# A change to a kernel

A Trainium2 kernel in raw Bass. Each change is traced through the code before it is run; then its result is given, and at the end why.

## The inputs

The reference program's inputs, by name, type and shape:

~~~text
x: float32 [16, 128, 512]
ctx_1024: float32 [16, 128, 256]
fside_BxSx2_0: float32 [16, 128, 2]
L0_xattn_Wq: float32 [512, 512]
L0_xattn_Wkv: float32 [256, 1024]
L0_xattn_Wout: float32 [512, 512]
L0_xattn_bout: float32 [512]
L0_ffn_gate_w: float32 [16, 512]
L0_ffn_bias: float32 [16]
L0_ffn_shared_w1: float32 [352, 512]
L0_ffn_shared_w3: float32 [352, 512]
L0_ffn_shared_w2: float32 [512, 352]
L0_ffn_w1: float32 [16, 352, 512]
L0_ffn_w3: float32 [16, 352, 512]
L0_ffn_w2: float32 [16, 512, 352]
~~~

## The kernel

This version passes the check below. Parts that the changes do not touch are left out, as marked.

~~~python
from contextlib import ExitStack
from math import pi
import concourse.bass as bass
from concourse import mybir
F32 = mybir.dt.float32
F16 = mybir.dt.float16
U32 = mybir.dt.uint32
I32 = mybir.dt.int32
ACT = mybir.ActivationFunctionType
ALU = mybir.AluOpType
AX_X = mybir.AxisListType.X
P = 128
B = 16
DIM, CTX_DIM = 512, 256
KC, KCC = DIM // P, CTX_DIM // P
HEADS, HD = 32, 16
PAIRS = HEADS // 2
STACK = 4 * HD
VW = HD + 1
CH = 4
NCH = HEADS // CH
HALF = HEADS // 2
RING = 4
GOT = 4
EARLY = 10
PLACED = 8
ROT = HD // 2
E, TOPK = 16, 2
INNER = 352
W13 = 2 * INNER
ICH = [(0, P), (P, P), (2 * P, INNER - 2 * P)]
T = B * P
GROUPS = B * TOPK
TILES = (T * TOPK) // P + E - 1
EPS = 1e-5
SCALE = HD ** -0.5
W_SCALE = 2.0 ** 8
ROUND = float(3 << 22)
class TileSems:
    def __init__(self, sem, stage, first, rows):
        self.first = first
# ... lines 42 to 54 left out
def build(nc, x, ctxT, pos, wq, wkv, wo, bout, gateT, gbias, s13, s2, e13, e2, out):
    with ExitStack() as stack:
        def sb(name, shape, dt=F32):
            return stack.enter_context(nc.sbuf_tensor(name, shape, dt))
        def ps(name, shape, dt=F32):
            return stack.enter_context(nc.psum_tensor(name, shape, dt))
        def sem(name):
            return stack.enter_context(nc.semaphore(name))
        xn2_dram = nc.dram_tensor("xn2_dram", [T, 2 * DIM], F16, kind="Internal").ap()
        y_dram = nc.dram_tensor("y_dram", [TILES * P, DIM], F32, kind="Internal").ap()
# ... lines 65 to 77 left out
        before = sb("before", [P, P], F16)
# ... lines 79 to 94 left out
        select = used_twice_too[:, 0:4 * DIM].bitcast(F16).rearrange("p (h t) -> p h t", t=P)
        kT = used_twice_too[:, 4 * DIM:8 * DIM].bitcast(F16).rearrange("p (m a t) -> p m a t", a=2, t=P)
        qT = used_twice_too[:, 8 * DIM:10 * DIM].bitcast(F16).rearrange("p (m t) -> p m t", t=P)
        vhi = sb("vhi", [P, 2, HEADS, VW], F16)
        vlo = sb("vlo", [P, 2, HEADS, VW], F16)
        rowmax = sb("rowmax", [P, HEADS])
        negmax = sb("negmax", [P, P], F16)
        negmaxT = sb("negmaxT", [P, P], F16)
        prob = sb("prob", [P, RING, CH * P])
        phi = sb("phi", [P, RING, CH * P], F16)
        plo = sb("plo", [P, RING, CH * P], F16)
        recip = sb("recip", [P, HALF])
        attn = sb("attn", [P, DIM])
        attnT = sb("attnT", [P, 2, KC, P], F16)
        xn2 = sb("xn2", [P, 2, DIM])
        xn2T = sb("xn2T", [P, KC, P])
# ... lines 111 to 131 left out
        token_no = sb("token_no", [P, GROUPS])
        row_no = sb("row_no", [P, P])
        row_is = prob[:].rearrange("p r n -> p (r n)").bitcast(F16).rearrange("p (g t) -> p g t", t=P)
        number_at = phi[:].rearrange("p r n -> p (r n)")[:, 0:GROUPS * TILES].rearrange("p (g t) -> p g t", t=TILES)
        tile_no = sb("tile_no", [P, TILES])
        tile_cmp = sb("tile_cmp", [P, TILES, E])
        tile_expert = sb("tile_expert", [P, TILES])
# ... lines 139 to 169 left out
        p_tr = ps("p_tr", [P, KC, P])
        p_qk = ps("p_qk", [P, 2 * DIM])
        p_v = ps("p_v", [P, DIM])
        p_st32 = ps("p_st", [P, 512])
        p_st = p_st32[:].bitcast(F16).rearrange("p (n t) -> p n t", t=P)
        p_sc = [ps(f"p_sc{n}", [P, CH * P]) for n in range(2)]
        p_pv = ps("p_pv", [P, 512])
        pv = p_pv[:, 0:HALF * VW].rearrange("p (h d) -> p h d", d=VW)
        p_xT = p_tr[:].rearrange("p c t -> p (c t)").bitcast(F16).rearrange("p (a c t) -> p a c t", a=2, t=P)
        p_g, p_u, p_hT = p_qk[:, 0:INNER], p_qk[:, DIM:DIM + INNER], p_v[:, 0:len(ICH) * P]
        p_y = p_sc
# ... lines 181 to 186 left out
        cleared = sem("cleared"); ident_ready = sem("ident_ready"); consts = sem("consts"); zeroed = sem("zeroed")
        trig = sem("trig"); sines = sem("sines"); rot_setup = sem("rot_setup"); tables_ready = sem("tables_ready"); w_bout = sem("w_bout");
        ln1_step = sem("ln1_step"); rstd1_ready = sem("rstd1_ready")
        xnT_done = sem("xnT_done"); xnT_hi = sem("xnT_hi"); xnT_lo = sem("xnT_lo")
        q_done = sem("q_done"); k_done = sem("k_done"); v_done = sem("v_done")
        q_ready = sem("q_ready"); k_ready = sem("k_ready"); vhi_ready = sem("vhi_ready"); vlo_ready = sem("vlo_ready")
        swapped = sem("swapped"); rot_step = sem("rot_step")
        hi_ready = sem("hi_ready"); lo_ready = sem("lo_ready"); parts_ready = sem("parts_ready")
        bias_added = sem("bias_added")
        st_done = sem("st_done"); qT_ready = sem("qT_ready"); kT_ready = [sem(f"kT_ready{g}") for g in range(2)]
        scored = sem("scored"); max_ready = sem("max_ready"); neg_step = sem("neg_step")
        negT_done = sem("negT_done"); negT_ready = sem("negT_ready")
        shifted = sem("shifted"); exp_ready = sem("exp_ready")
        phi_ready = sem("phi_ready"); plo_ready = sem("plo_ready")
        pv_done = sem("pv_done"); recip_ready = sem("recip_ready"); attn_ready = sem("attn_ready")
        attnT_done = sem("attnT_done"); attnT_hi = sem("attnT_hi"); attnT_lo = sem("attnT_lo")
        wo_done = sem("wo_done"); ln2_step = sem("ln2_step"); rstd2_ready = sem("rstd2_ready")
        xn2T_done = sem("xn2T_done"); xn2T_ready = sem("xn2T_ready")
        xn2_hi = sem("xn2_hi"); xn2_lo = sem("xn2_lo")
# ... lines 206 to 224 left out
        x_t = x.rearrange("b p d -> p b d")
        out_t = out.rearrange("b p d -> p b d")
        block = stack.enter_context(nc.Block())
        def later(b, n):
            return not isinstance(b, int) or b >= n
        def pipeline(body, eng, first, last, loop_from, loops, ahead=()):
            def step(b, par):
                def on(d, part, *args):
                    if isinstance(b, int) and b + d == 0 and part in ahead:
                        return
                    if not isinstance(b, int) or 0 <= b + d < B:
                        part(b + d, (par + d) % 2, *args)
                body(b, on)
            for b in range(first, loop_from):
                step(b, b % 2)
            with eng.Fori(0, loops) as r:
                for u in range(2):
                    step(r * 2 + (loop_from + u), (loop_from + u) % 2)
            for b in range(loop_from + 2 * loops, last + 1):
                step(b, b % 2)
# ... lines 245 to 292 left out
        def split_no(n):
            return n - (EARLY - 2)
# ... lines 295 to 324 left out
            def step(b, on):
                on(4, load_ctx)
                if isinstance(b, int) and b == B:
                    sp.wait_ge(xn2_stored, 3 * 16)
                    for n in range(2):
                        sp.dma_start(xe[:, n].rearrange("p a d -> p (a d)"), xn2_dram[n * P:(n + 1) * P]).then_inc(early.xe_loaded[n], 16)
                on(-1, store_xn2)
# ... lines 332 to 396 left out
        def _(pe):
            def transpose_rows(rows, done):
                for c in range(KC):
                    mm = pe.transpose(p_tr[:, c, :], rows[:, c * P:(c + 1) * P], ident[:])
                mm.then_inc(done, 1)
# ... lines 402 to 408 left out
            PARTS = [(0, 0), (0, 1), (1, 0)]
            def product(to, rows, w, c, last):
                for r_part, w_part in PARTS:
                    mm = pe.matmul(to, rows[:, r_part, c, :], w[:, w_part, c, :],
                                   start=(c == 0 and r_part + w_part == 0), stop=(c == last and r_part == 1))
                return mm
# ... lines 415 to 434 left out
            def project_v(b, par, c):
                if c == 0:
                    pe.wait_ge(ctx_lo, b + 1)
                    if later(b, 2):
                        pe.wait_ge(ln2_step, b * 5 - 9)
                    elif later(b, 1):
                        pe.wait_ge(vlo_ready, b)
                mm = product(p_v[:], ctx16[:, par], wkv16[:, :, :, DIM:2 * DIM], c, KCC - 1)
                if c == KCC - 1:
                    mm.then_inc(v_done, 1)
# ... lines 445 to 473 left out
                                   kT[:, pair].rearrange("p a t -> p (a t)"), start=True, stop=True)
                mm.then_inc(scored, 1)
            def negmax_transpose(b, par):
                pe.wait_ge(neg_step, b * 2 + 2)
                pe.wait_ge(kT_ready[1], b * 2 + 2)
                pe.transpose(p_st[:, 0, :], negmax[:], ident16[:]).then_inc(negT_done, 1)
            def shifted_scores(b, par, c):
                if c == 0:
                    pe.wait_ge(negT_ready, b + 1)
                if c >= 2:
                    pe.wait_ge(exp_ready, b * NCH + c - 1)
                for n in range(CH):
                    h = CH * c + n
                    to = p_sc[c % 2][:, n * P:(n + 1) * P]
                    pe.matmul(to, kT[:, h // 2, h % 2, :], qT[:, h // 2, :], start=True, stop=False)
                    mm = pe.matmul(to, select[:, h, :], negmaxT[:], start=False, stop=True)
                mm.then_inc(shifted, 1)
            def weigh_values(b, par, c):
                if c == 0:
                    pe.wait_ge(vlo_ready, b + 1)
                    if later(b, 1):
                        pe.wait_ge(attn_ready, b * 2)
                if c == NCH // 2:
                    pe.wait_ge(attn_ready, b * 2 + 1)
                pe.wait_ge(plo_ready, b * NCH + c + 1)
                for n in range(CH):
                    h = CH * c + n
                    to = pv[:, h % HALF, :]
                    w_hi, w_lo = (t[:, c % RING, n * P:(n + 1) * P] for t in (phi, plo))
                    pe.matmul(to, w_hi, vhi[:, par, h, :], start=True, stop=False)
                    pe.matmul(to, w_hi, vlo[:, par, h, :], start=False, stop=False)
                    mm = pe.matmul(to, w_lo, vhi[:, par, h, :], start=False, stop=True)
                mm.then_inc(pv_done, 1)
            def attn_transpose(b, par):
                pe.wait_ge(attn_ready, b * 2 + 2)
                last_xn = B if isinstance(b, int) and b + 3 > B else b + 3
                pe.wait_ge(xnT_lo, last_xn)
                if isinstance(b, int) and b + 3 > B:
                    pe.wait_ge(logits_kept, b)
                transpose_rows(attn, attnT_done)
            def project_out(b, par, c):
                if c == 0:
                    pe.wait_ge(attnT_lo, b + 1)
                    if not later(b, 1):
                        pe.wait_ge(w_lo, KCC + 2 * KC)
                    last_v = B if isinstance(b, int) and b + 2 > B else b + 2
                    pe.wait_ge(vlo_ready, last_v)
                    if isinstance(b, int) and b + 2 > B:
                        pe.wait_ge(ln2_step, b * 5 - 4)
                mm = product(p_v[:], attnT, wo16, c, KC - 1)
                if c == KC - 1:
                    mm.then_inc(wo_done, 1)
            def xn2_transpose(b, par):
                pe.wait_ge(ln2_step, b * 5 + 5)
                pe.wait_ge(attnT_lo, b + 1)
                transpose_rows(xn2[:, par], xn2T_done)
            def gate_logits(b, par):
                pe.wait_ge(xn2T_ready, b + 1)
                for c in range(KC):
                    mm = pe.matmul(p_tr[:, 0, 0:E], xn2T[:, c, :], gate_sb[:, c, :], start=(c == 0), stop=(c == KC - 1))
                mm.then_inc(gate_done, 1)
            pe.wait_ge(ident_ready, 1)
            xn_transpose(0, 0)
            def step(b, on):
                if isinstance(b, int) and b == 0:
                    pe.wait_ge(w_late, 2 * 16)
                    pe.wait_ge(consts, 1)
                on(-1, attn_transpose)
                on(2, project_k, 0)
                on(0, negmax_transpose)
                on(2, project_k, 1)
                on(0, shifted_scores, 0)
                on(0, shifted_scores, 1)
                on(-1, project_out, 0)
                on(0, shifted_scores, 2)
                on(-1, project_out, 1)
                on(-1, project_out, 2)
                on(-1, project_out, 3)
                on(0, weigh_values, 0)
                on(0, shifted_scores, 3)
                on(0, weigh_values, 1)
                on(0, shifted_scores, 4)
                on(0, shifted_scores, 5)
                on(1, project_v, 0)
                on(0, shifted_scores, 6)
                on(0, shifted_scores, 7)
                on(1, stack_transpose, 0)
                on(0, weigh_values, 2)
                on(1, project_v, 1)
                on(-1, xn2_transpose)
                on(1, stack_transpose, 1)
                on(0, weigh_values, 3)
                on(-1, gate_logits)
                on(2, xn_transpose)
                on(1, stack_transpose, 2)
                on(1, scores, 0)
                on(1, scores, 1)
                on(0, weigh_values, 4)
                on(0, weigh_values, 5)
                on(0, weigh_values, 6)
                on(1, stack_transpose, 3)
                on(0, weigh_values, 7)
                on(1, scores, 2)
                on(2, project_q, 0)
                on(1, scores, 3)
                on(2, project_q, 1)
                on(1, scores, 4)
                on(2, project_q, 2)
                on(1, scores, 5)
                on(1, scores, 6)
                on(2, project_q, 3)
                on(1, scores, 7)
# ... lines 586 to 672 left out
        def _(act):
# ... lines 674 to 684 left out
            def k_copy(b, par):
                act.wait_ge(k_done, b + 1)
                if later(b, 1):
                    act.wait_ge(rot_step, b * 2 - 1)
                    act.wait_ge(swapped, b * 2)
                act.activation(qk[:, DIM:2 * DIM], p_qk[:, DIM:2 * DIM], ACT.Copy, scale=1 / W_SCALE).then_inc(k_ready, 1)
            def vhi_copy(b, par):
                act.wait_ge(v_done, b + 1)
                if later(b, 2):
                    act.wait_ge(pv_done, b * NCH - NCH)
                act.activation(vhi[:, par, :, 0:HD], p_v[:].rearrange("p (h d) -> p h d", d=HD), ACT.Copy, scale=1 / W_SCALE).then_inc(vhi_ready, 1)
            def hi_copy(b, par):
                act.wait_ge(rot_step, b * 2 + 2)
                if later(b, 1):
                    act.wait_ge(st_done, b * 4)
                act.copy(parts[:, :, 0:HD], rot[:].rearrange("p (h d) -> p h d", d=HD)).then_inc(hi_ready, 1)
# ... lines 701 to 710 left out
            def exp(b, par, c):
                act.wait_ge(shifted, b * NCH + c + 1)
                if later(b, 1) or c >= RING:
                    act.wait_ge(plo_ready, b * NCH + c + 1 - RING)
                act.activation(prob[:, c % RING, :], p_sc[c % 2][:], ACT.Exp, scale=SCALE).then_inc(exp_ready, 1)
            def attnT_copy(b, par):
                act.wait_ge(attnT_done, b + 1)
                if later(b, 1):
                    act.wait_ge(wo_done, b)
                act.copy(attnT[:, 0], p_tr[:]).then_inc(attnT_hi, 1)
            def xn2T_copy(b, par):
                act.wait_ge(xn2T_done, b + 1)
                act.copy(xn2T[:], p_tr[:]).then_inc(xn2T_ready, 1)
# ... lines 724 to 740 left out
            def split_shared():
                act.wait_ge(w_shared, 3 * 16)
                act.wait_ge(shifted, B * NCH)
                for c in (0, 2, 1, 3):
                    act.activation(split["shared"][0][:, 0, c], w13[:, 0, c], ACT.Copy, scale=W_SCALE).then_inc(hi13, 1)
                for c, (i, k) in enumerate(ICH):
                    act.activation(split["shared"][1][0:k, 0, c], w2[0:k, 0, c], ACT.Copy, scale=W_SCALE).then_inc(hi2, 1)
# ... lines 748 to 758 left out
            def step(b, on):
                on(0, exp, 1)
                on(0, exp, 2)
                on(1, hi_copy)
                on(0, exp, 3)
                on(0, exp, 4)
                on(0, exp, 5)
                on(0, exp, 6)
                on(1, qT_copy, 0)
                on(-1, xn2_high)
                on(-1, xn2T_copy)
                on(0, exp, 7)
                on(-1, keep_logits)
                on(1, vhi_copy)
                on(2, xnT_copy)
                on(1, qT_copy, 1)
                on(3, ctx_high)
                on(2, k_copy)
                on(1, kT_copy)
                on(2, q_copy)
                on(0, attnT_copy)
                on(1, exp, 0)
                if isinstance(b, int) and b == B - 1:
                    split_shared()
                if isinstance(b, int) and b == -2:
                    weights_high(wo16, wo_in, KC, w_o)
# ... lines 785 to 839 left out
        def _(dve):
# ... lines 841 to 852 left out
            def row(b):
                return stream[:, bass.ds(b, 1), :].rearrange("p o d -> p (o d)")
# ... lines 855 to 873 left out
            def xnT_low(b, par):
                dve.wait_ge(xnT_hi, b + 1)
                dve.tensor_tensor(xnT[:, 1], p_tr[:], xnT[:, 0], ALU.subtract).then_inc(xnT_lo, 1)
            def attnT_low(b, par):
                dve.wait_ge(attnT_hi, b + 1)
                dve.tensor_tensor(attnT[:, 1], p_tr[:], attnT[:, 0], ALU.subtract).then_inc(attnT_lo, 1)
            def weights_low(to, rows, chunks, before_them):
                for c in range(chunks):
                    dve.wait_ge(w_hi, before_them + c + 1)
                    dve.scalar_tensor_tensor(to[:, 1, c], rows[:, c], W_SCALE, to[:, 0, c], ALU.mult, ALU.subtract).then_inc(w_lo, 1)
            def residual(b, par):
                dve.wait_ge(wo_done, b + 1)
                dve.wait_ge(bias_added, b + 1)
                dve.scalar_tensor_tensor(row(b), p_v[:], 1 / W_SCALE, row(b), ALU.mult, ALU.add).then_inc(ln2_step, 1)
            def vlo_make(b, par):
                dve.wait_ge(vhi_ready, b + 1)
                dve.scalar_tensor_tensor(vlo[:, par, :, 0:HD], p_v[:].rearrange("p (h d) -> p h d", d=HD), 1 / W_SCALE,
                                         vhi[:, par, :, 0:HD], ALU.mult, ALU.subtract).then_inc(vlo_ready, 1)
            def rotate_cos(b, par):
                dve.wait_ge(q_ready, b + 1)
                dve.wait_ge(k_ready, b + 1)
                if later(b, 1):
                    dve.wait_ge(lo_ready, b)
                c = cos_t[:, bass.ds(b, 1), :].broadcast_to([P, 2 * HEADS, HD])
                dve.tensor_tensor(rot[:].rearrange("p (h d) -> p h d", d=HD), qk[:].rearrange("p (h d) -> p h d", d=HD), c, ALU.mult).then_inc(rot_step, 1)
# ... lines 899 to 913 left out
            def row_max(b, par, c):
                dve.wait_ge(scored, b * NCH + c + 1)
                if c == 0 and later(b, 1):
                    dve.wait_ge(neg_step, b * 2)
                dve.tensor_reduce(rowmax[:, CH * c:CH * c + CH], p_sc[c % 2][:].rearrange("p (h t) -> p h t", t=P),
                                  AX_X, ALU.max).then_inc(max_ready, 1)
            def neg_max(b, par):
                dve.wait_ge(max_ready, b * NCH + NCH)
                if later(b, 1):
                    dve.wait_ge(negT_done, b)
                dve.tensor_scalar(negmax[:, 0:HEADS], rowmax[:], -1.0, None, ALU.mult).then_inc(neg_step, 1)
                dve.wait_ge(neg_step, b * 2 + 1)
                dve.scalar_tensor_tensor(negmax[:, HEADS:2 * HEADS], rowmax[:], -1.0, negmax[:, 0:HEADS],
                                         ALU.mult, ALU.subtract).then_inc(neg_step, 1)
            def neg_copy(b, par):
                dve.wait_ge(negT_done, b + 1)
                if later(b, 1):
                    dve.wait_ge(shifted, b * NCH)
                dve.tensor_copy(negmaxT[:], p_st[:, 0, :]).then_inc(negT_ready, 1)
            def phi_make(b, par, c):
                dve.wait_ge(exp_ready, b * NCH + c + 1)
                if later(b, 1) or c >= RING:
                    dve.wait_ge(pv_done, b * NCH + c + 1 - RING)
                dve.tensor_copy(phi[:, c % RING, :], prob[:, c % RING, :]).then_inc(phi_ready, 1)
            def normalise(b, par, half):
                dve.wait_ge(pv_done, b * NCH + (half + 1) * (NCH // 2))
                if half:
                    dve.wait_ge(attn_ready, b * 2 + 1)
                elif later(b, 1):
                    dve.wait_ge(attnT_done, b)
                dve.reciprocal(recip[:], pv[:, :, HD]).then_inc(recip_ready, 1)
                dve.wait_ge(recip_ready, b * 2 + half + 1)
                to = attn[:].rearrange("p (h d) -> p h d", d=HD)[:, half * HALF:(half + 1) * HALF, :]
                dve.tensor_tensor(to, pv[:, :, 0:HD], recip[:].rearrange("p (h o) -> p h o", o=1).broadcast_to([P, HALF, HD]),
                                  ALU.mult).then_inc(attn_ready, 1)
            def w2_low(to, par, c):
                k = ICH[c][1]
                dve.scalar_tensor_tensor(to[1][0:k, 1, c], w2[0:k, par, c], W_SCALE, to[1][0:k, 0, c],
                                         ALU.mult, ALU.subtract).then_inc(lo2, 1)
            def w13_low(to, par, c):
                dve.scalar_tensor_tensor(to[0][:, 1, c], w13[:, par, c], W_SCALE, to[0][:, 0, c],
                                         ALU.mult, ALU.subtract).then_inc(lo13_dve, 1)
            def split_shared():
                dve.wait_ge(w_shared, 3 * 16)
                for c, at in ((2, 2), (1, 3), (3, 4)):
                    dve.wait_ge(hi13, at)
                    w13_low(split["shared"], 0, c)
                for c in range(len(ICH)):
                    dve.wait_ge(hi2, c + 1)
                    w2_low(split["shared"], 0, c)
# ... lines 964 to 969 left out
            dve.memset(negmax[:].bitcast(F32), 0.0)
            dve.memset(hidden[:], 0.0)
            dve.memset(used_twice_too[:, 4 * DIM:8 * DIM], 0.0)
            dve.memset(vhi[:], 1.0)
            dve.memset(vlo[:], 0.0).then_inc(zeroed, 1)
            dve.wait_ge(pos_loaded, 16)
            half = ROT // 2
            for p in range(2):
# ... lines 978 to 997 left out
            dve.wait_ge(tables_ready, 1)
            def step(b, on):
                on(0, kT_copy)
                on(-1, normalise, 0)
                on(-1, phi_make, 7)
                on(0, vlo_make)
                on(0, row_max, 0)
                on(1, xnT_low)
                on(0, row_max, 1)
                on(0, row_max, 2)
                on(-1, normalise, 1)
                on(0, row_max, 3)
                on(0, row_max, 4)
                on(0, row_max, 5)
                on(0, row_max, 6)
                on(0, row_max, 7)
                on(0, neg_max)
                on(0, neg_copy)
                on(-1, attnT_low)
                if isinstance(b, int) and b == B - 0:
                    split_shared()
                on(1, rotate_cos)
                on(0, phi_make, 0)
                on(1, rotate_add)
                on(0, phi_make, 1)
                on(0, phi_make, 2)
                on(2, ln1_norm)
                on(-1, residual)
                on(3, ln1_stats)
                on(-1, ln2_stats)
                on(1, parts_double)
                on(0, phi_make, 3)
                on(0, phi_make, 4)
                on(-1, ln2_norm)
                on(0, phi_make, 5)
                on(0, phi_make, 6)
                if isinstance(b, int) and b == -2:
                    weights_low(wo16, wo_in, KC, KCC + KC)
            pipeline(step, dve, -3, B, 3, (B - 6) // 2, ahead=[ln1_stats, ln1_norm, xnT_low])
# ... lines 1037 to 1166 left out
        def _(pool):
# ... lines 1168 to 1170 left out
            def rstd1_make(b, par):
                rstd(ln1_step, b * 4 + 3, rstd1, mv1, rstd1_ready)
# ... lines 1173 to 1191 left out
            pool.memset(before[:], 1.0).then_inc(cleared, 1)
            pool.memset(select, 0.0).then_inc(cleared, 1)
            pool.memset(ones16[:], 1.0).then_inc(cleared, 1)
            pool.memset(ye[:, 0], 0.0).then_inc(cleared, 1)
            pool.memset(one_e[:], 1.0).then_inc(cleared, 1)
            pool.iota(row_no[:], [[1, P]], base=0, channel_multiplier=0, allow_small_or_imprecise_dtypes=True).then_inc(cleared, 1)
            pool.iota(token_no[:], [[P, B], [0, TOPK]], base=0, channel_multiplier=1, allow_small_or_imprecise_dtypes=True).then_inc(cleared, 1)
            pool.iota(expert_no[:], [[1, E]], base=0, channel_multiplier=0, allow_small_or_imprecise_dtypes=True).then_inc(cleared, 1)
            pool.iota(tile_no[:], [[1, TILES]], base=0, channel_multiplier=0, allow_small_or_imprecise_dtypes=True).then_inc(cleared, 1)
            pool.wait_ge(cleared, 15)
            pool.affine_select(out=before[:], in_=before[:], compare_op=ALU.is_gt, fill=0.0, base=0,
                               pattern=[[1, P]], channel_multiplier=-1).then_inc(cleared, 1)
            for a in range(2):
                pool.wait_ge(cleared, 16 + a)
                rows = select[32 * a:32 * a + HEADS]
                pool.affine_select(out=rows, in_=rows, compare_op=ALU.not_equal, fill=1.0, base=0,
                                   pattern=[[-1, HEADS], [0, P]], channel_multiplier=1).then_inc(cleared, 1)
            pool.wait_ge(cleared, 18)
            pool.nop().then_inc(consts, 1)
            def row(b):
                return stream[:, bass.ds(b, 1), :].rearrange("p o d -> p (o d)")
# ... lines 1213 to 1226 left out
            def lo_make(b, par):
                pool.wait_ge(hi_ready, b + 1)
                pool.tensor_tensor(parts[:, :, HD:2 * HD], rot[:].rearrange("p (h d) -> p h d", d=HD), parts[:, :, 0:HD],
                                   ALU.subtract).then_inc(lo_ready, 1)
            def plo_make(b, par, c):
                pool.wait_ge(phi_ready, b * NCH + c + 1)
                if later(b, 1) or c >= RING:
                    pool.wait_ge(pv_done, b * NCH + c + 1 - RING)
                pool.tensor_tensor(plo[:, c % RING, :], prob[:, c % RING, :], phi[:, c % RING, :], ALU.subtract).then_inc(plo_ready, 1)
            pool.wait_ge(tables_ready, 1)
            def w13_low(to, par, number):
                pool.wait_ge(hi13, number * KC - (KC - 1))
                if later(number, 2):
                    pool.wait_ge(lo13_pool, number - 1)
                pool.tensor_tensor(scaled, w13[:, par, 0], w_scale[:].broadcast_to([P, W13]), ALU.mult).then_inc(w13_scaled, 1)
                pool.wait_ge(w13_scaled, number)
                pool.tensor_tensor(to[0][:, 1, 0], scaled, to[0][:, 0, 0], ALU.subtract).then_inc(lo13_pool, 1)
            def split_shared():
                pool.wait_ge(rot_step, 2 * B)
                w13_low(split["shared"], 0, 1)
# ... lines 1247 to 1249 left out
            pool.wait_ge(w_bout, 16)
            def step(b, on):
                on(2, lo_make)
                on(1, plo_make, 2)
                on(0, rstd2_make)
                on(1, plo_make, 3)
                on(1, plo_make, 4)
                on(1, plo_make, 5)
                on(1, plo_make, 6)
                on(1, plo_make, 7)
                on(1, bias_add)
                on(-1, xn2_low)
                on(4, ctx_low)
                on(3, rotate_swapped)
                on(4, rstd1_make)
                on(2, plo_make, 0)
                on(2, plo_make, 1)
                if isinstance(b, int) and b == B - 1:
                    split_shared()
            pipeline(step, pool, -4, B, 1, (B - 5) // 2, ahead=[rstd1_make, ctx_low])
# ... lines 1270 to 1298 left out
def kernel(**inputs):
# ... lines 1300 to 1302 left out
    def turned(a):
        return np.ascontiguousarray(np.swapaxes(np.asarray(a), -1, -2))
# ... lines 1305 to 1318 left out
    args = {k: nc.dram_tensor(k, v.shape, mybir.dt.from_np(v.dtype), kind="ExternalInput").ap() for k, v in arrays.items()}
    out = nc.dram_tensor("out", (B, P, DIM), F32, kind="ExternalOutput").ap()
# ... lines 1321 to 1324 left out
~~~

## The check

Each version is built for the chip and then run in the instruction-level simulator with its race detector on. The run must end, and the outputs must be finite and agree with the reference within bounds. A version can fail by a data race, a semaphore race, a deadlock, NaN or inf, wrong values, a read of memory that it has not written, or a refusal by the build. The simulator fills memory that was never written with NaN and refuses most reads of bytes that still belong to an earlier tile.

## Change 1, to the kernel above

~~~diff
--- before.py
+++ after.py
@@ -16,7 +16,6 @@
 HEADS, HD = 32, 16
 PAIRS = HEADS // 2
 STACK = 4 * HD
-VW = HD + 1
 CH = 4
 NCH = HEADS // CH
 HALF = HEADS // 2
@@ -95,16 +94,15 @@
         select = used_twice_too[:, 0:4 * DIM].bitcast(F16).rearrange("p (h t) -> p h t", t=P)
         kT = used_twice_too[:, 4 * DIM:8 * DIM].bitcast(F16).rearrange("p (m a t) -> p m a t", a=2, t=P)
         qT = used_twice_too[:, 8 * DIM:10 * DIM].bitcast(F16).rearrange("p (m t) -> p m t", t=P)
-        vhi = sb("vhi", [P, 2, HEADS, VW], F16)
-        vlo = sb("vlo", [P, 2, HEADS, VW], F16)
-        rowmax = sb("rowmax", [P, HEADS])
+        vpad = sb("vpad", [P, 2, HEADS, 2 * HD])
+        head_row = sb("head_row", [P, 4, 2 * HD])
+        spread_to = sb("spread_to", [P, 2, P])
         negmax = sb("negmax", [P, P], F16)
         negmaxT = sb("negmaxT", [P, P], F16)
         prob = sb("prob", [P, RING, CH * P])
-        phi = sb("phi", [P, RING, CH * P], F16)
-        plo = sb("plo", [P, RING, CH * P], F16)
-        recip = sb("recip", [P, HALF])
-        attn = sb("attn", [P, DIM])
+        recip = sb("recip", [P, P])
+        summed_v = sb("summed_v", [P, 2, 2 * P])
+        attn = sb("attn", [P, 2, 2 * P])
         attnT = sb("attnT", [P, 2, KC, P], F16)
         xn2 = sb("xn2", [P, 2, DIM])
         xn2T = sb("xn2T", [P, KC, P])
@@ -132,7 +130,7 @@
         token_no = sb("token_no", [P, GROUPS])
         row_no = sb("row_no", [P, P])
         row_is = prob[:].rearrange("p r n -> p (r n)").bitcast(F16).rearrange("p (g t) -> p g t", t=P)
-        number_at = phi[:].rearrange("p r n -> p (r n)")[:, 0:GROUPS * TILES].rearrange("p (g t) -> p g t", t=TILES)
+        number_at = vpad[:].rearrange("p b h d -> p (b h d)").bitcast(F16)[:, 0:GROUPS * TILES].rearrange("p (g t) -> p g t", t=TILES)
         tile_no = sb("tile_no", [P, TILES])
         tile_cmp = sb("tile_cmp", [P, TILES, E])
         tile_expert = sb("tile_expert", [P, TILES])
@@ -174,7 +172,7 @@
         p_st = p_st32[:].bitcast(F16).rearrange("p (n t) -> p n t", t=P)
         p_sc = [ps(f"p_sc{n}", [P, CH * P]) for n in range(2)]
         p_pv = ps("p_pv", [P, 512])
-        pv = p_pv[:, 0:HALF * VW].rearrange("p (h d) -> p h d", d=VW)
+        pv_sum = p_pv[:, 2 * P:3 * P]
         p_xT = p_tr[:].rearrange("p c t -> p (c t)").bitcast(F16).rearrange("p (a c t) -> p a c t", a=2, t=P)
         p_g, p_u, p_hT = p_qk[:, 0:INNER], p_qk[:, DIM:DIM + INNER], p_v[:, 0:len(ICH) * P]
         p_y = p_sc
@@ -189,17 +187,16 @@
         ln1_step = sem("ln1_step"); rstd1_ready = sem("rstd1_ready")
         xnT_done = sem("xnT_done"); xnT_hi = sem("xnT_hi"); xnT_lo = sem("xnT_lo")
         q_done = sem("q_done"); k_done = sem("k_done"); v_done = sem("v_done")
-        q_ready = sem("q_ready"); k_ready = sem("k_ready"); vhi_ready = sem("vhi_ready"); vlo_ready = sem("vlo_ready")
+        q_ready = sem("q_ready"); k_ready = sem("k_ready"); v_ready = sem("v_ready")
         swapped = sem("swapped"); rot_step = sem("rot_step")
         hi_ready = sem("hi_ready"); lo_ready = sem("lo_ready"); parts_ready = sem("parts_ready")
         bias_added = sem("bias_added")
         st_done = sem("st_done"); qT_ready = sem("qT_ready"); kT_ready = [sem(f"kT_ready{g}") for g in range(2)]
-        scored = sem("scored"); max_ready = sem("max_ready"); neg_step = sem("neg_step")
+        scored = sem("scored"); max_ready = sem("max_ready")
         negT_done = sem("negT_done"); negT_ready = sem("negT_ready")
         shifted = sem("shifted"); exp_ready = sem("exp_ready")
-        phi_ready = sem("phi_ready"); plo_ready = sem("plo_ready")
-        pv_done = sem("pv_done"); recip_ready = sem("recip_ready"); attn_ready = sem("attn_ready")
-        attnT_done = sem("attnT_done"); attnT_hi = sem("attnT_hi"); attnT_lo = sem("attnT_lo")
+        pv_done = sem("pv_done"); summed_v_kept = sem("summed_v_kept"); recip_ready = sem("recip_ready"); spread_done = sem("spread_done"); attn_ready = sem("attn_ready")
+        attnT_hi = sem("attnT_hi"); attnT_lo = sem("attnT_lo")
         wo_done = sem("wo_done"); ln2_step = sem("ln2_step"); rstd2_ready = sem("rstd2_ready")
         xn2T_done = sem("xn2T_done"); xn2T_ready = sem("xn2T_ready")
         xn2_hi = sem("xn2_hi"); xn2_lo = sem("xn2_lo")
@@ -225,6 +222,11 @@
         x_t = x.rearrange("b p d -> p b d")
         out_t = out.rearrange("b p d -> p b d")
         block = stack.enter_context(nc.Block())
+        def head(c, n):
+            return 2 * CH * (c // 2) + 2 * n + c % 2
+        v_part = vpad[:].rearrange("p b (m a) d -> p b m (a d)", a=2)
+        v_part = bass.AP(v_part.tensor, v_part.offset, [v_part.ap[0], [HEADS * 2 * HD, 2], [4 * HD, PAIRS], [3 * HD, 2], [1, HD]])
+        attn_rows = attn[:].rearrange("p a n -> p (a n)").rearrange("p (c t) -> p c t", t=P)
         def later(b, n):
             return not isinstance(b, int) or b >= n
         def pipeline(body, eng, first, last, loop_from, loops, ahead=()):
@@ -438,7 +440,7 @@
                     if later(b, 2):
                         pe.wait_ge(ln2_step, b * 5 - 9)
                     elif later(b, 1):
-                        pe.wait_ge(vlo_ready, b)
+                        pe.wait_ge(v_ready, b)
                 mm = product(p_v[:], ctx16[:, par], wkv16[:, :, :, DIM:2 * DIM], c, KCC - 1)
                 if c == KCC - 1:
                     mm.then_inc(v_done, 1)
@@ -474,7 +476,7 @@
                                    kT[:, pair].rearrange("p a t -> p (a t)"), start=True, stop=True)
                 mm.then_inc(scored, 1)
             def negmax_transpose(b, par):
-                pe.wait_ge(neg_step, b * 2 + 2)
+                pe.wait_ge(max_ready, b * NCH + NCH)
                 pe.wait_ge(kT_ready[1], b * 2 + 2)
                 pe.transpose(p_st[:, 0, :], negmax[:], ident16[:]).then_inc(negT_done, 1)
             def shifted_scores(b, par, c):
@@ -483,41 +485,41 @@
                 if c >= 2:
                     pe.wait_ge(exp_ready, b * NCH + c - 1)
                 for n in range(CH):
-                    h = CH * c + n
+                    h = head(c, n)
                     to = p_sc[c % 2][:, n * P:(n + 1) * P]
                     pe.matmul(to, kT[:, h // 2, h % 2, :], qT[:, h // 2, :], start=True, stop=False)
                     mm = pe.matmul(to, select[:, h, :], negmaxT[:], start=False, stop=True)
                 mm.then_inc(shifted, 1)
             def weigh_values(b, par, c):
                 if c == 0:
-                    pe.wait_ge(vlo_ready, b + 1)
+                    pe.wait_ge(v_ready, b + 1)
                     if later(b, 1):
                         pe.wait_ge(attn_ready, b * 2)
                 if c == NCH // 2:
                     pe.wait_ge(attn_ready, b * 2 + 1)
-                pe.wait_ge(plo_ready, b * NCH + c + 1)
+                pe.wait_ge(exp_ready, b * NCH + c + 1)
+                first, last = c % 4 == 0, c % 4 == 3
+                block = slice(c % 4 // 2 * P, (c % 4 // 2 + 1) * P)
                 for n in range(CH):
-                    h = CH * c + n
-                    to = pv[:, h % HALF, :]
-                    w_hi, w_lo = (t[:, c % RING, n * P:(n + 1) * P] for t in (phi, plo))
-                    pe.matmul(to, w_hi, vhi[:, par, h, :], start=True, stop=False)
-                    pe.matmul(to, w_hi, vlo[:, par, h, :], start=False, stop=False)
-                    mm = pe.matmul(to, w_lo, vhi[:, par, h, :], start=False, stop=True)
+                    pe.matmul(p_pv[2 * HD * n:2 * HD * (n + 1), block], vpad[:, par, head(c, n), :], prob[:, c % RING, n * P:(n + 1) * P],
+                              start=first, stop=c % 2 == 1, skip_group_check=True)
+                for n in range(CH):
+                    mm = pe.matmul(pv_sum[2 * HD * n:2 * HD * (n + 1), :], head_row[:, c % 4, :], prob[:, c % RING, n * P:(n + 1) * P],
+                                   start=False, stop=last, skip_group_check=True)
                 mm.then_inc(pv_done, 1)
-            def attn_transpose(b, par):
-                pe.wait_ge(attn_ready, b * 2 + 2)
-                last_xn = B if isinstance(b, int) and b + 3 > B else b + 3
-                pe.wait_ge(xnT_lo, last_xn)
-                if isinstance(b, int) and b + 3 > B:
-                    pe.wait_ge(logits_kept, b)
-                transpose_rows(attn, attnT_done)
+            def spread_recip(b, par, half):
+                pe.wait_ge(summed_v_kept, b * 2 + half + 1)
+                pe.wait_ge(recip_ready, b * 2 + half + 1)
+                for n in range(2):
+                    mm = pe.matmul(p_pv[:, n * P:(n + 1) * P], spread_to[:, n, :], recip[:], start=True, stop=True)
+                mm.then_inc(spread_done, 1)
             def project_out(b, par, c):
                 if c == 0:
                     pe.wait_ge(attnT_lo, b + 1)
                     if not later(b, 1):
                         pe.wait_ge(w_lo, KCC + 2 * KC)
                     last_v = B if isinstance(b, int) and b + 2 > B else b + 2
-                    pe.wait_ge(vlo_ready, last_v)
+                    pe.wait_ge(v_ready, last_v)
                     if isinstance(b, int) and b + 2 > B:
                         pe.wait_ge(ln2_step, b * 5 - 4)
                 mm = product(p_v[:], attnT, wo16, c, KC - 1)
@@ -525,7 +527,8 @@
                     mm.then_inc(wo_done, 1)
             def xn2_transpose(b, par):
                 pe.wait_ge(ln2_step, b * 5 + 5)
-                pe.wait_ge(attnT_lo, b + 1)
+                last_xn = B if isinstance(b, int) and b + 3 > B else b + 3
+                pe.wait_ge(xnT_lo, last_xn)
                 transpose_rows(xn2[:, par], xn2T_done)
             def gate_logits(b, par):
                 pe.wait_ge(xn2T_ready, b + 1)
@@ -538,7 +541,6 @@
                 if isinstance(b, int) and b == 0:
                     pe.wait_ge(w_late, 2 * 16)
                     pe.wait_ge(consts, 1)
-                on(-1, attn_transpose)
                 on(2, project_k, 0)
                 on(0, negmax_transpose)
                 on(2, project_k, 1)
@@ -564,6 +566,7 @@
                 on(1, stack_transpose, 1)
                 on(0, weigh_values, 3)
                 on(-1, gate_logits)
+                on(0, spread_recip, 0)
                 on(2, xn_transpose)
                 on(1, stack_transpose, 2)
                 on(1, scores, 0)
@@ -577,6 +580,7 @@
                 on(2, project_q, 0)
                 on(1, scores, 3)
                 on(2, project_q, 1)
+                on(0, spread_recip, 1)
                 on(1, scores, 4)
                 on(2, project_q, 2)
                 on(1, scores, 5)
@@ -688,11 +692,11 @@
                     act.wait_ge(rot_step, b * 2 - 1)
                     act.wait_ge(swapped, b * 2)
                 act.activation(qk[:, DIM:2 * DIM], p_qk[:, DIM:2 * DIM], ACT.Copy, scale=1 / W_SCALE).then_inc(k_ready, 1)
-            def vhi_copy(b, par):
+            def v_copy(b, par):
                 act.wait_ge(v_done, b + 1)
                 if later(b, 2):
                     act.wait_ge(pv_done, b * NCH - NCH)
-                act.activation(vhi[:, par, :, 0:HD], p_v[:].rearrange("p (h d) -> p h d", d=HD), ACT.Copy, scale=1 / W_SCALE).then_inc(vhi_ready, 1)
+                act.activation(v_part[:, par], p_v[:].rearrange("p (m a d) -> p m a d", a=2, d=HD), ACT.Copy, scale=1 / W_SCALE).then_inc(v_ready, 1)
             def hi_copy(b, par):
                 act.wait_ge(rot_step, b * 2 + 2)
                 if later(b, 1):
@@ -711,13 +715,18 @@
             def exp(b, par, c):
                 act.wait_ge(shifted, b * NCH + c + 1)
                 if later(b, 1) or c >= RING:
-                    act.wait_ge(plo_ready, b * NCH + c + 1 - RING)
+                    act.wait_ge(pv_done, b * NCH + c + 1 - RING)
                 act.activation(prob[:, c % RING, :], p_sc[c % 2][:], ACT.Exp, scale=SCALE).then_inc(exp_ready, 1)
-            def attnT_copy(b, par):
-                act.wait_ge(attnT_done, b + 1)
+            def summed_v_copy(b, par, half):
+                act.wait_ge(pv_done, b * NCH + (half + 1) * (NCH // 2))
+                if later(b, 1):
+                    act.wait_ge(attn_ready, b * 2 - 1 + half)
+                act.copy(summed_v[:, half], p_pv[:, 0:2 * P]).then_inc(summed_v_kept, 1)
+            def attnT_high(b, par):
+                act.wait_ge(attn_ready, b * 2 + 2)
                 if later(b, 1):
                     act.wait_ge(wo_done, b)
-                act.copy(attnT[:, 0], p_tr[:]).then_inc(attnT_hi, 1)
+                act.copy(attnT[:, 0], attn_rows).then_inc(attnT_hi, 1)
             def xn2T_copy(b, par):
                 act.wait_ge(xn2T_done, b + 1)
                 act.copy(xn2T[:], p_tr[:]).then_inc(xn2T_ready, 1)
@@ -768,15 +777,17 @@
                 on(-1, xn2_high)
                 on(-1, xn2T_copy)
                 on(0, exp, 7)
+                on(0, summed_v_copy, 0)
                 on(-1, keep_logits)
-                on(1, vhi_copy)
+                on(1, v_copy)
                 on(2, xnT_copy)
                 on(1, qT_copy, 1)
                 on(3, ctx_high)
                 on(2, k_copy)
                 on(1, kT_copy)
+                on(0, summed_v_copy, 1)
                 on(2, q_copy)
-                on(0, attnT_copy)
+                on(0, attnT_high)
                 on(1, exp, 0)
                 if isinstance(b, int) and b == B - 1:
                     split_shared()
@@ -874,9 +885,6 @@
             def xnT_low(b, par):
                 dve.wait_ge(xnT_hi, b + 1)
                 dve.tensor_tensor(xnT[:, 1], p_tr[:], xnT[:, 0], ALU.subtract).then_inc(xnT_lo, 1)
-            def attnT_low(b, par):
-                dve.wait_ge(attnT_hi, b + 1)
-                dve.tensor_tensor(attnT[:, 1], p_tr[:], attnT[:, 0], ALU.subtract).then_inc(attnT_lo, 1)
             def weights_low(to, rows, chunks, before_them):
                 for c in range(chunks):
                     dve.wait_ge(w_hi, before_them + c + 1)
@@ -885,10 +893,6 @@
                 dve.wait_ge(wo_done, b + 1)
                 dve.wait_ge(bias_added, b + 1)
                 dve.scalar_tensor_tensor(row(b), p_v[:], 1 / W_SCALE, row(b), ALU.mult, ALU.add).then_inc(ln2_step, 1)
-            def vlo_make(b, par):
-                dve.wait_ge(vhi_ready, b + 1)
-                dve.scalar_tensor_tensor(vlo[:, par, :, 0:HD], p_v[:].rearrange("p (h d) -> p h d", d=HD), 1 / W_SCALE,
-                                         vhi[:, par, :, 0:HD], ALU.mult, ALU.subtract).then_inc(vlo_ready, 1)
             def rotate_cos(b, par):
                 dve.wait_ge(q_ready, b + 1)
                 dve.wait_ge(k_ready, b + 1)
@@ -914,38 +918,24 @@
             def row_max(b, par, c):
                 dve.wait_ge(scored, b * NCH + c + 1)
                 if c == 0 and later(b, 1):
-                    dve.wait_ge(neg_step, b * 2)
-                dve.tensor_reduce(rowmax[:, CH * c:CH * c + CH], p_sc[c % 2][:].rearrange("p (h t) -> p h t", t=P),
-                                  AX_X, ALU.max).then_inc(max_ready, 1)
-            def neg_max(b, par):
-                dve.wait_ge(max_ready, b * NCH + NCH)
-                if later(b, 1):
                     dve.wait_ge(negT_done, b)
-                dve.tensor_scalar(negmax[:, 0:HEADS], rowmax[:], -1.0, None, ALU.mult).then_inc(neg_step, 1)
-                dve.wait_ge(neg_step, b * 2 + 1)
-                dve.scalar_tensor_tensor(negmax[:, HEADS:2 * HEADS], rowmax[:], -1.0, negmax[:, 0:HEADS],
-                                         ALU.mult, ALU.subtract).then_inc(neg_step, 1)
+                dve.tensor_reduce(negmax[:, CH * c:CH * c + CH], p_sc[c % 2][:].rearrange("p (h t) -> p h t", t=P),
+                                  AX_X, ALU.max, negate=True).then_inc(max_ready, 1)
             def neg_copy(b, par):
                 dve.wait_ge(negT_done, b + 1)
                 if later(b, 1):
                     dve.wait_ge(shifted, b * NCH)
                 dve.tensor_copy(negmaxT[:], p_st[:, 0, :]).then_inc(negT_ready, 1)
-            def phi_make(b, par, c):
-                dve.wait_ge(exp_ready, b * NCH + c + 1)
-                if later(b, 1) or c >= RING:
-                    dve.wait_ge(pv_done, b * NCH + c + 1 - RING)
-                dve.tensor_copy(phi[:, c % RING, :], prob[:, c % RING, :]).then_inc(phi_ready, 1)
+            def sums_invert(b, par, half):
+                dve.wait_ge(pv_done, b * NCH + (half + 1) * (NCH // 2))
+                if half or later(b, 1):
+                    dve.wait_ge(spread_done, b * 2 + half)
+                dve.reciprocal(recip[:], pv_sum).then_inc(recip_ready, 1)
             def normalise(b, par, half):
-                dve.wait_ge(pv_done, b * NCH + (half + 1) * (NCH // 2))
-                if half:
-                    dve.wait_ge(attn_ready, b * 2 + 1)
-                elif later(b, 1):
-                    dve.wait_ge(attnT_done, b)
-                dve.reciprocal(recip[:], pv[:, :, HD]).then_inc(recip_ready, 1)
-                dve.wait_ge(recip_ready, b * 2 + half + 1)
-                to = attn[:].rearrange("p (h d) -> p h d", d=HD)[:, half * HALF:(half + 1) * HALF, :]
-                dve.tensor_tensor(to, pv[:, :, 0:HD], recip[:].rearrange("p (h o) -> p h o", o=1).broadcast_to([P, HALF, HD]),
-                                  ALU.mult).then_inc(attn_ready, 1)
+                dve.wait_ge(spread_done, b * 2 + half + 1)
+                if later(b, 1):
+                    dve.wait_ge(attnT_lo, b)
+                dve.tensor_tensor(attn[:, half], p_pv[:, 0:2 * P], summed_v[:, half], ALU.mult).then_inc(attn_ready, 1)
             def w2_low(to, par, c):
                 k = ICH[c][1]
                 dve.scalar_tensor_tensor(to[1][0:k, 1, c], w2[0:k, par, c], W_SCALE, to[1][0:k, 0, c],
@@ -970,8 +960,7 @@
             dve.memset(negmax[:].bitcast(F32), 0.0)
             dve.memset(hidden[:], 0.0)
             dve.memset(used_twice_too[:, 4 * DIM:8 * DIM], 0.0)
-            dve.memset(vhi[:], 1.0)
-            dve.memset(vlo[:], 0.0).then_inc(zeroed, 1)
+            dve.memset(vpad[:], 0.0).then_inc(zeroed, 1)
             dve.wait_ge(pos_loaded, 16)
             half = ROT // 2
             for p in range(2):
@@ -998,39 +987,30 @@
             dve.wait_ge(tables_ready, 1)
             def step(b, on):
                 on(0, kT_copy)
+                on(-1, sums_invert, 0)
+                on(0, row_max, 0)
                 on(-1, normalise, 0)
-                on(-1, phi_make, 7)
-                on(0, vlo_make)
-                on(0, row_max, 0)
+                on(0, row_max, 1)
                 on(1, xnT_low)
-                on(0, row_max, 1)
+                on(-1, sums_invert, 1)
                 on(0, row_max, 2)
+                on(0, row_max, 3)
                 on(-1, normalise, 1)
-                on(0, row_max, 3)
                 on(0, row_max, 4)
                 on(0, row_max, 5)
                 on(0, row_max, 6)
                 on(0, row_max, 7)
-                on(0, neg_max)
                 on(0, neg_copy)
-                on(-1, attnT_low)
                 if isinstance(b, int) and b == B - 0:
                     split_shared()
                 on(1, rotate_cos)
-                on(0, phi_make, 0)
                 on(1, rotate_add)
-                on(0, phi_make, 1)
-                on(0, phi_make, 2)
                 on(2, ln1_norm)
                 on(-1, residual)
                 on(3, ln1_stats)
                 on(-1, ln2_stats)
                 on(1, parts_double)
-                on(0, phi_make, 3)
-                on(0, phi_make, 4)
                 on(-1, ln2_norm)
-                on(0, phi_make, 5)
-                on(0, phi_make, 6)
                 if isinstance(b, int) and b == -2:
                     weights_low(wo16, wo_in, KC, KCC + KC)
             pipeline(step, dve, -3, B, 3, (B - 6) // 2, ahead=[ln1_stats, ln1_norm, xnT_low])
@@ -1192,21 +1172,30 @@
             pool.memset(before[:], 1.0).then_inc(cleared, 1)
             pool.memset(select, 0.0).then_inc(cleared, 1)
             pool.memset(ones16[:], 1.0).then_inc(cleared, 1)
+            pool.memset(head_row[:], 0.0).then_inc(cleared, 1)
+            pool.memset(spread_to[:], 0.0).then_inc(cleared, 1)
             pool.memset(ye[:, 0], 0.0).then_inc(cleared, 1)
             pool.memset(one_e[:], 1.0).then_inc(cleared, 1)
             pool.iota(row_no[:], [[1, P]], base=0, channel_multiplier=0, allow_small_or_imprecise_dtypes=True).then_inc(cleared, 1)
             pool.iota(token_no[:], [[P, B], [0, TOPK]], base=0, channel_multiplier=1, allow_small_or_imprecise_dtypes=True).then_inc(cleared, 1)
             pool.iota(expert_no[:], [[1, E]], base=0, channel_multiplier=0, allow_small_or_imprecise_dtypes=True).then_inc(cleared, 1)
             pool.iota(tile_no[:], [[1, TILES]], base=0, channel_multiplier=0, allow_small_or_imprecise_dtypes=True).then_inc(cleared, 1)
-            pool.wait_ge(cleared, 15)
+            pool.wait_ge(cleared, 17)
             pool.affine_select(out=before[:], in_=before[:], compare_op=ALU.is_gt, fill=0.0, base=0,
                                pattern=[[1, P]], channel_multiplier=-1).then_inc(cleared, 1)
             for a in range(2):
-                pool.wait_ge(cleared, 16 + a)
+                pool.wait_ge(cleared, 18 + a)
                 rows = select[32 * a:32 * a + HEADS]
                 pool.affine_select(out=rows, in_=rows, compare_op=ALU.not_equal, fill=1.0, base=0,
                                    pattern=[[-1, HEADS], [0, P]], channel_multiplier=1).then_inc(cleared, 1)
-            pool.wait_ge(cleared, 18)
+            pool.wait_ge(cleared, 20)
+            for s in range(4):
+                pool.memset(head_row[:, s, s:2 * HD:4], 1.0).then_inc(cleared, 1)
+            for n in range(2):
+                pool.affine_select(out=spread_to[:, n].rearrange("p (j a d) -> p j a d", a=2, d=HD),
+                                   in_=spread_to[:, n].rearrange("p (j a d) -> p j a d", a=2, d=HD), compare_op=ALU.not_equal, fill=1.0,
+                                   base=-2 * n, pattern=[[-2 * HD, 4], [-1, 2], [0, HD]], channel_multiplier=1).then_inc(cleared, 1)
+            pool.wait_ge(cleared, 26)
             pool.nop().then_inc(consts, 1)
             def row(b):
                 return stream[:, bass.ds(b, 1), :].rearrange("p o d -> p (o d)")
@@ -1228,11 +1217,9 @@
                 pool.wait_ge(hi_ready, b + 1)
                 pool.tensor_tensor(parts[:, :, HD:2 * HD], rot[:].rearrange("p (h d) -> p h d", d=HD), parts[:, :, 0:HD],
                                    ALU.subtract).then_inc(lo_ready, 1)
-            def plo_make(b, par, c):
-                pool.wait_ge(phi_ready, b * NCH + c + 1)
-                if later(b, 1) or c >= RING:
-                    pool.wait_ge(pv_done, b * NCH + c + 1 - RING)
-                pool.tensor_tensor(plo[:, c % RING, :], prob[:, c % RING, :], phi[:, c % RING, :], ALU.subtract).then_inc(plo_ready, 1)
+            def attnT_low(b, par):
+                pool.wait_ge(attnT_hi, b + 1)
+                pool.tensor_tensor(attnT[:, 1], attn_rows, attnT[:, 0], ALU.subtract).then_inc(attnT_lo, 1)
             pool.wait_ge(tables_ready, 1)
             def w13_low(to, par, number):
                 pool.wait_ge(hi13, number * KC - (KC - 1))
@@ -1250,20 +1237,13 @@
             pool.wait_ge(w_bout, 16)
             def step(b, on):
                 on(2, lo_make)
-                on(1, plo_make, 2)
                 on(0, rstd2_make)
-                on(1, plo_make, 3)
-                on(1, plo_make, 4)
-                on(1, plo_make, 5)
-                on(1, plo_make, 6)
-                on(1, plo_make, 7)
                 on(1, bias_add)
                 on(-1, xn2_low)
                 on(4, ctx_low)
                 on(3, rotate_swapped)
                 on(4, rstd1_make)
-                on(2, plo_make, 0)
-                on(2, plo_make, 1)
+                on(1, attnT_low)
                 if isinstance(b, int) and b == B - 1:
                     split_shared()
             pipeline(step, pool, -4, B, 1, (B - 5) // 2, ahead=[rstd1_make, ctx_low])
~~~

### Trace

1. Hunks in order.
 - Constants: VW goes.
 - SBUF: vhi, vlo, rowmax, phi and plo go. vpad [P,2,32,32] F32, head_row, spread_to and summed_v arrive. recip becomes [P,P] and attn [P,2,256].
 - number_at moves from phi to vpad; pv_sum = p_pv columns 256:384.
 - Semaphores: v_ready, summed_v_kept and spread_done arrive; neg_step, phi_ready, plo_ready, attnT_done and the vhi/vlo pair go.
 - head(), v_part and attn_rows are added.
 - PE: weigh_values is transposed (V stationary, prob moving), spread_recip is added, attn_transpose is removed, and xn2_transpose changes a wait.
 - ACT: v_copy, summed_v_copy and attnT_high; exp waits pv_done.
 - DVE: negated row_max into F16, sums_invert, a new normalise, new order.
 - Pool: constants, `cleared` counts, attnT_low in place of plo_make.

2. Space. Removed or replaced, per partition: 4352 + 8192 + 128 + 64 + 2048 = 14784 bytes. Added: 8192 + 512 + 1024 + 512 + 2048 + 2048 = 14336. The footprint shrinks. number_at needs 32·47 = 1504 F16 elements of vpad's 4096.

3. Layout. v_part strides are 1024, 64, 48, 1, so the even head of a pair lands at columns 0:16 of its row and the odd head at 16:32 of the next; the largest offset is 15·64+48+15 = 1023. `head(c, n)` = 8(c//2)+2n+c%2, so c=0 takes heads 0,2,4,6 and c=1 takes 1,3,5,7. Output partition 32n+16a+d of block c%4//2 is feature 128(c//2)+32n+16a+d. attn_rows chunk 2·half+block is that same c//2, which is the lhsT layout project_out wants.

4. Who zeroes vpad's other halves? `dve.memset(vpad[:], 0.0).then_inc(zeroed, 1)` stands where vhi's memset stood, under the same semaphore. v_copy rewrites only the value halves, and waits `pv_done, b * NCH - NCH`, which covers all weighing of b-2, the last user of that parity.

5. Do the accumulation bits in p_pv's one bank survive? At c%4=0 each n starts in its own quadrant 32n; the Trainium skill's PSUM page says a start clears the bank only over the quadrants written. Block 0 then accumulates at c=1. Block 1 at c=2 finds clear bits and overwrites, then c=3 adds. pv_sum comes after all four starts with start=False: it overwrites at c=0 and adds at c=1..3. spread_recip's starts clear bits, not data, and the next half starts afresh. Sums are sound.

6. Do sums reach the right heads? head_row[:, s, s::4] = 1 gives row 32n+r the sum of slot r%4; the other slots add zero. Every row is positive, so the reciprocal is finite. The affine condition p-2n-32j-a = 0 sets spread_to where p = 32j+2n+a: quadrant j, slot 2n+a. That is the slot of block n, head parity a. It matches step 3.

7. Constant counts. Two more memsets raise 15 to 17; `before` makes 18, the two selects 20, then four memsets and two affine_selects 26. The waits read 17, 18+a, 20, 26. PE waits consts at b=0, before its first weigh_values.

8. Does dropping the low part of the maximum hurt? Columns 32:64 of negmax stay zero from the memset, so select adds only the F16 value. The same shift enters numerator and sum, so the softmax is unchanged. row_max c=0 waits negT_done b, and the transpose waits max_ready 8b+8. The reduction is a max, not an accumulation, so an F16 result loses only rounding.

9. prob ring: exp(b,4) waits pv_done 8b+1, meaning weigh 0. PE issues weigh 0 before shifted 3, weigh 1 before shifted 4, and weigh 2 after shifted 7. shifted 6 needs exp 4, hence weigh 0; shifted 7 needs exp 5, hence weigh 1. Both are already issued. exp 7 needs weigh 3, which stands after stack_transpose 1; qT_copy 0 precedes exp 7 on ACT. No cycle appears.

10. Can spread_recip 0 hang? It needs summed_v_copy 0 (ACT, right after exp 7) and sums_invert(b,0), which follows DVE kT_copy(b+1). kT_copy and the stacks' waits are left out. The old order already had weigh 4 depend on that kT_copy through normalise, so it cannot need stack 3. It would hang only if it needed stack 2, now behind spread_recip 0. Which stack it needs is not printed; kT_ready[1] closing p_st and scores 0 before stack 3 agree with an order q, k, q, k, under which stack 1 suffices. No finding.

11. Second half: weigh 7, scores 2, scores 3, spread_recip 1. DVE reaches sums_invert 1 after row_max 1, then row_max 2 and 3 need only scores 2 and 3. ACT has summed_v_copy 1 before q_copy, whose project_q 3 is later. attnT_high(b) then waits attn_ready 2b+2, from normalise after row_max 3. No cycle.

12. Pool order: step b ends with attnT_low(b+1), after rotate_swapped(b+3), whose q_copy and k_copy precede attnT_high(b+1) on ACT. lo_make(b+3) follows and needs hi_copy from ACT's next step. Steps -1..14 cover batches 0..15.

13. p_tr: attn_transpose carried the tail wait on logits_kept. Is xn2_transpose(14) unordered with keep_logits(13)? ACT issues keep_logits(13) in step 14 before attnT_high(14); the skill calls ScalarE strict FIFO. Then come attnT_hi, attnT_lo, wo_done, residual and `ln2_step, b * 5 + 5`. The read is over. For b=13, xnT_lo ≥ 16 covers the last xn_transpose.

14. Buffer reuse. recip: sums_invert waits spread_done 2b+half. summed_v: waits attn_ready 2b-1+half. attn: normalise waits attnT_lo b. p_pv: spread waits both readers; weigh 4 waits attn_ready 2b+1. All close.

15. Do ACT and DVE meet in p_pv? `act.copy(summed_v[:, half], p_pv[:, 0:2 * P])` and `dve.reciprocal(recip[:], pv_sum)` both wait only pv_done, with nothing between them. They are reads of disjoint columns in one bank and the same quadrants. No bytes conflict, but the skill's PSUM page counts two reads as a collision on hardware. Whether the check counts read against read cannot be settled on the page. This stays open.

16. Legality: Pool touches only SBUF, normalise has one PSUM input, and outputs of 32 rows start at 0/32/64/96.

17. Forecast: values, counts and orders close. The riskiest access is the pair of unordered reads in step 15; before PE overwrites, both are closed by spread_recip's waits on summed_v_kept and recip_ready. A bank-conflict report is the main remaining fault, the hidden kT_copy wait the second. A pass is the likelier result.

Verdict before the run: it passes the check (chance of passing: 70 in 100).

### Result

The version failed with a data race.

~~~text
PsumBankConflict: PSUM bank conflict (core 0): Activation READ(p_pv) and the earlier DVE READ(p_pv) both use PSUM bank 7, partitions 0-31, and nothing orders them: the earlier instruction is DVE instruction #75 and engine Activation is only synchronized with DVE instructions through #72.
Prior Instruction I-5355 : DVE Reciprocal wait:S[pv_done]>=4 out=[dt.float32@recip_set:[[128, 128], [1, 128]]] in=[dt.float32@p_pv_set+256:[[512, 128], [1, 128]]]  update:S[recip_ready]++1
Current Instruction I-4175 : ACT TensorCopy wait:S[pv_done]>=4 out=[dt.float32@summed_v_set:[[512, 128], [1, 256]]] in=[dt.float32@p_pv_set:[[512, 128], [1, 256]]]  update:S[summed_v_kept]++1
~~~

## Trying a fix

Step 15 left this fault open. In p_pv, bank 7, batch 0's first half, both sides wait only pv_done>=4: the DVE reciprocal, instruction #75, and the ACT copy into summed_v, whose knowledge of DVE ends at #72. `sums_invert` must wait for `summed_v_kept`, in both halves.

~~~diff
--- before.py
+++ after.py
@@ -931,4 +931,5 @@
                 if half or later(b, 1):
                     dve.wait_ge(spread_done, b * 2 + half)
+                dve.wait_ge(summed_v_kept, b * 2 + half + 1)
                 dve.reciprocal(recip[:], pv_sum).then_inc(recip_ready, 1)
             def normalise(b, par, half):
~~~

The count b * 2 + half + 1 names exactly this half's copy, so the reciprocal follows it, and no storage is added. The new risk is a cycle: both copies need weighing and ACT work that precede the matching reciprocal's results, and spread_recip already waits for both. Left-out waits in qT_copy and kT_copy, or another bank conflict hidden behind this one, remain the doubt. A pass is more likely. Chance of passing: 75 in 100.

The patched version passed the check.

The pass confirms that the wait orders both halves' reads of `p_pv`; the patched version was not run on a chip. It cures the fault, giving up the overlap of copy and reciprocal. The cause's "must wait" is too strong: an order between the reads is what is needed, and a wait in `summed_v_copy` on `recip_ready` would also give one, though that order was not tried. The `summed_v_kept` wait in `spread_recip` is now implied by `recip_ready`.

## Why change 1 failed

The rule, from the Trainium skill's PSUM page: two engines may not use one PSUM bank and quadrant unordered, reads against reads included, even at disjoint columns.

In its printed lines, the kernel before the change read `p_pv` on DVE alone, in `normalise`, so no second reader had to be ordered.

A chip would be harmed if the reads overlapped: the page measured ScalarE-read with VectorE-read as `PSUM_COLLISION`, with wrong data. This kernel on a chip: not run.

The trace in hindsight. Step 15 found the exact pair and then left it open: "Whether the check counts read against read cannot be settled on the page." The check's text names a data race and no bank conflict, so it does not say how two reads count. But the page the step cited counts two reads as a collision by bank and quadrant, not by bytes, and that made a report the safer forecast. Step 17 nevertheless ranked it below a pass.

Step 15's "both wait only pv_done" is exact for the first half of b=0. Later halves add `spread_done` or `attn_ready` waits, which reach only earlier halves and do not order the pair. Step 14's close of `p_pv` tested only readers against PE's overwrite, not the readers against each other.

Recounted, the 14784 and 14336 bytes, the 1504 elements and the `cleared` totals 17, 18, 20 and 26 are right. The possible hang of step 10 did not appear in the patched version, which leaves the PE step order alone.

To carry over. When a change lets a second engine use a PSUM bank, look for a wait or a chain of waits that orders its accesses, reads included, against the first engine's in the same bank and quadrant, even at disjoint columns. A shared wait on the producer orders neither against the other.
